# A change to a kernel

A Trainium2 kernel in raw Bass. Each change is traced through the code before it is run; then its result is given, and at the end why.

## The inputs

From the reference program:

~~~python
kernel_name = 'mk_lm_tower_d2_tok_ids2048_r4_e3a833'
~~~

The reference program's inputs, by name, type and shape:

~~~text
x: int32 [8, 512]
L0_tok_emb_table: float32 [50257, 128]
L0_tok_conv_w: float32 [128, 128, 3]
L0_tok_conv_b: float32 [128]
L0_tok_spos0: float32 [128, 128]
L0_tok_spos1: float32 [128, 128]
L0_attn_wq: float32 [512, 512]
L0_attn_wk: float32 [128, 512]
L0_attn_wv: float32 [128, 512]
L0_attn_wo: float32 [512, 512]
L0_ffn_ln_gamma: float32 [512]
L0_ffn_ln_beta: float32 [512]
L0_ffn_spline_bases: float32 [64, 8, 16]
L0_ffn_spline_slopes: float32 [64, 8, 16]
L0_ffn_output_scale: float32 [64]
L1_attn_W_qkv: float32 [1536, 512]
L1_attn_b_qkv: float32 [1536]
L1_attn_W_out: float32 [512, 512]
L1_attn_b_out: float32 [512]
L1_ffn_gate_w: float32 [512, 8]
L1_ffn_w1: float32 [8, 512, 256]
L1_ffn_b1: float32 [8, 256]
L1_ffn_w2: float32 [8, 256, 512]
L1_ffn_b2: float32 [8, 512]
L1_ffn_shared_w1: float32 [512, 512]
L1_ffn_shared_b1: float32 [512]
L1_ffn_shared_w2: float32 [512, 512]
L1_ffn_shared_b2: float32 [512]
~~~

## The kernel

This version passes the check below. Parts that the changes do not touch are left out, as marked.

~~~python
from contextlib import ExitStack
import numpy as np
import concourse.bass as bass
from concourse import mybir
F32 = mybir.dt.float32
F32R = mybir.dt.float32r
BF16 = mybir.dt.bfloat16
U32 = mybir.dt.uint32
ALU = mybir.AluOpType
ACT = mybir.ActivationFunctionType
AX = mybir.AxisListType
ds = bass.ds
P = 128
B = 8
T = 512
D = T
NT = T // P
E_CH = 128
TAPS = 3
EPS = 1e-5
NTILE, SLICE, GRID = 64, 8, 16
NCLUSTER = 8
BIG = 1e30
H0, G0, DH0 = 32, 4, 16
H1, DH1 = 16, 32
E, HID = 8, 256
LOOKUP = 2 * SLICE * GRID + 3
# ... lines 28 to 55 left out
def flat(ap):
    return ap.rearrange("p a n -> p (a n)")
class Attention:
    def __init__(self, nc, ctx, name, heads, dh, shared_keys, q_planes, k_planes):
# ... lines 60 to 64 left out
        def sem(n):
            return ctx.enter_context(nc.semaphore(f"{name}_{n}"))
        self.stored = sem("qk_stored")
# ... lines 68 to 86 left out
    def units(self, b, gp, x):
        return (b * self.pairs + gp) * 32 + x + 1
    def copies(self, b, gp, x):
        return (b * self.pairs + gp) * 16 + x // 4 * 2 + x % 2 + 1
    def groups(self, b, gp, x):
        return (b * self.pairs + gp) * 2 + x // 16 + 1
    def copied(self, x):
        return self.copied_v if x % 4 >= 2 else self.copied_a
def load_heads(sp, at, b, gp):
    for g2 in range(2):
        it = b * at.pairs + gp
        sp.wait_ge(at.qk_free, it * 2 + g2 + 1)
        for n, (qp, kp) in enumerate(((0, 0), (0, 1), (1, 0))):
            rows = slice(n * at.dh, (n + 1) * at.dh)
            heads = (gp * 2 + g2) * 4
            sp.dma_start(at.q[g2][rows].bitcast(F32), at.q_planes[ds(b * 2 + qp, 1), ds(heads, 4)]
                         .rearrange("a h d s -> d (a h) s")).then_inc(at.loaded[g2], 16)
            keys = gp * 2 + g2 if at.shared else heads
            sp.dma_start(at.k[g2][rows].bitcast(F32), at.k_planes[ds(b * 2 + kp, 1), ds(keys, at.nk)]
                         .rearrange("a h d s -> d (a h) s")).then_inc(at.loaded[g2], 16)
# ... lines 107 to 170 left out
def attend_act(act, at, ps, b, gp, first, steps):
    for s in steps:
        x = s
        if x < 32:
            g2, j, i = x // 16, x % 16 // 4, x % 4
            act.wait_ge(at.max, at.units(b, gp, x))
            if not first or x >= 4:
                act.wait_ge(at.probs_t, at.units(b, gp, x - 4))
            act.activation(at.p[i][:, 0:(i + 1) * P], ps[i][:, 0:(i + 1) * P], ACT.Exp,
                           bias=at.mx[:, x % 8:x % 8 + 1], scale=1.0,
                           accum_out=at.sums[:, g2, i, j:j + 1]).then_inc(at.probs, 1)
        x = s - 4
        if x < 32 and x % 4 < 2 and (not first or x >= 0):
            act.wait_ge(at.probs_t, at.units(b, gp, x))
            if not first or x >= 4:
                act.wait_ge(at.pv, at.units(b, gp, x - 4))
            act.copy(at.pt[x % 4][:, 0:(x % 4 + 1) * P],
                     ps[4 + x % 2][:, 0:(x % 4 + 1) * P]).then_inc(at.copied_a, 1)
def over_pairs(eng, at, steps):
    steps(0, True, range(32))
    if at.pairs > 2:
        with eng.Fori(1, at.pairs) as gp:
            steps(gp, False, range(32))
    else:
        steps(1, False, range(32))
    steps(at.pairs - 1, False, range(32, 40))
def carry_wait(eng, carried):
    eng.sem_inc(carried, 1)
class Norm:
    def __init__(self, ctx, nc, name, per):
        self.per = per
        self.carried = ctx.enter_context(nc.semaphore(f"{name}_carried"))
        self.var = ctx.enter_context(nc.semaphore(f"{name}_var"))
        self.rstd = ctx.enter_context(nc.semaphore(f"{name}_rstd"))
# ... lines 205 to 209 left out
def norm_dve(dve, link, nm, x, out, b, k):
    for t in range(NT):
        last = dve.bn_stats(nm.stats[:, t], x[:, t])
    link(last)
    carry_wait(dve, nm.carried)
    for t in range(NT):
        last = dve.bn_aggr(nm.mv[:, t], nm.stats[:, t])
    link(last)
    dve.tensor_scalar(nm.ve[:], nm.mv[:, :, 1], EPS, None, ALU.add).then_inc(nm.var, 1)
    dve.wait_ge(nm.rstd, b * nm.per + k + 1)
    for t in range(NT):
        last = dve.tensor_scalar(out[:, t], x[:, t], nm.mv[:, t, 0:1], nm.r[:, t:t + 1], ALU.subtract, ALU.mult)
    return last
def norm_pool(pool, nm, power, b, k):
    pool.wait_ge(nm.var, b * nm.per + k + 1)
    pool.tensor_tensor(nm.r[:], nm.ve[:], power[:, 0:NT], ALU.pow).then_inc(nm.rstd, 1)
def chain(eng, sem, base, done):
    def link(ins):
        done[0] += 1
        ins.then_inc(sem, 1)
        eng.wait_ge(sem, base + done[0])
    return link
def phase_one(nc, keep, a, scratch):
    with ExitStack() as ctx:
        def sb(name, shape, dt=F32):
            return ctx.enter_context(nc.sbuf_tensor("a_" + name, shape, dt))
        def sem(name):
            return ctx.enter_context(nc.semaphore("a_" + name))
        ps = [ctx.enter_context(nc.psum_tensor(f"a_ps{i}", [P, T], F32)) for i in range(8)]
        at = Attention(nc, ctx, "a_at", H0, DH0, True, scratch["q0"], scratch["k0"])
# ... lines 240 to 314 left out
        tok_ready = sem("tok_ready")
# ... lines 316 to 334 left out
        o_psum = sem("o_psum")
        xn_ready = sem("xn_ready")
        hn_ready = sem("hn_ready")
        hn_out = sem("hn_out")
# ... lines 339 to 341 left out
        h_used = sem("h_used")
        dve_chain = sem("dve_chain")
        DVE_STEPS = 24
        with nc.Block() as block:
            @block.sync
            def _(sp):
                sp.dma_start(ids[:], a["ids"]).then_inc(ids_in, 16)
                for n, (_, c, w) in enumerate(wparts):
                    sp.dma_start(raw[:, :, c:c + w], a[("wq", "wk", "wv", "wo")[n]]).then_inc(raw_in, 16)
                loads = [(square, a["c_square"]), (pe_t, a["c_pe"]), (convw, a["convw"]), (spos, a["spos"]),
                         (slopes, a["slopes_rows"]),
                         (small, a["c_small"].partition_broadcast(P)), (convb, a["convb"].partition_broadcast(P)),
                         (gamma, a["gamma"].partition_broadcast(P)), (beta, a["beta"].partition_broadcast(P))]
                for to, of in loads:
                    sp.dma_start(to[:], of).then_inc(consts, 16)
                assert len(loads) == 9
                with sp.Fori(0, B) as b:
                    for m in range(NT + 1):
                        sp.wait_ge(qlo_ready, b * 5 + m + 1)
                        for plane, half in enumerate((qh, ql)):
                            to = (scratch["q0"][ds(b * 2 + plane, 1), m * 8:(m + 1) * 8] if m < NT
                                  else scratch["k0"][ds(b * 2 + plane, 1)])
                            sp.dma_start(to.rearrange("a h d s -> (a h d) s"), half[:, m].bitcast(F32)).then_inc(at.stored, 16)
                    sp.wait_ge(at.stored, b * 160 + 160)
                    load_heads(sp, at, b, 0)
                    with sp.Fori(1, at.pairs) as gp:
                        load_heads(sp, at, b, gp)
                    sp.wait_ge(hn_ready, b + 1)
                    sp.dma_start(scratch["h1"][ds(b, 1)].rearrange("a p n -> (a p) n"),
                                 hn[:].rearrange("p t n -> p (t n)")).then_inc(hn_out, 16)
                sp.wait_ge(hn_out, B * 16)
            @block.gpsimd
            def _(pool):
                pool.memset(power[:], -0.5).then_inc(pool_set, 1)
                pool.wait_ge(pool_set, 1)
                pool.wait_ge(ids_in, 16)
                pool.wait_ge(consts, 9 * 16)
                with pool.Fori(0, B) as b:
                    pool.wait_ge(tok_ready, b * 2)
                    pool.tensor_copy(ids_now[:], ids[:, ds(b * NT, NT)]).then_inc(ids_set, 1)
                    pool.wait_ge(ids_set, b + 1)
                    carry_wait(pool, pool_carried)
                    for t in range(NT):
                        pool.indirect_dma_start(
                            out=emb[:, t], out_offset=None, in_=a["table"],
                            in_offset=bass.IndirectOffsetOnAxis(ap=ids_now[:, t:t + 1], axis=0)).then_inc(emb_in, 16)
                    for k in range(2):
                        norm_pool(pool, nm, power, b, k)
                    pool.wait_ge(xn_ready, b + 1)
                    pool.wait_ge(hn_out, b * 16)
                    pool.tensor_tensor(hn[:], h[:], x[:], ALU.add).then_inc(hn_ready, 1)
                    norm_pool(pool, nm, power, b, 2)
                    pool.wait_ge(xn2_ready, b + 1)
                    pool.tensor_tensor(xf[:], xf[:], gamma[:].unsqueeze(1).to_broadcast([P, NT, D]), ALU.mult).then_inc(xf_ready, 1)
                    pool.wait_ge(xf_ready, b * 2 + 1)
                    pool.tensor_tensor(xf[:], xf[:], beta[:].unsqueeze(1).to_broadcast([P, NT, D]), ALU.add).then_inc(xf_ready, 1)
            @block.scalar
            def _(act):
                act.wait_ge(raw_in, 64)
                for w, c, n in wparts:
                    act.activation(w[:], raw[:, :, c:c + n], ACT.Sign).then_inc(w_ready, 1)
                act.wait_ge(ssum_ready, 1)
                act.activation(ssign[:], ssum[:], ACT.Sign).then_inc(ssign_ready, 1)
                act.wait_ge(bf_ready, 5)
                with act.Fori(0, B) as b:
                    for z in range(2):
                        act.wait_ge(tmx_ready, b * 2 + z + 1)
                        if z == 0:
                            act.wait_ge(h_used, b)
                        for t in range(NT):
                            last = act.activation(texp[:, t], tok[z][:, t], ACT.Exp, bias=tmx[:, t:t + 1], scale=1.0,
                                                  accum_out=tsum[:, t:t + 1])
                        last.then_inc(texp_ready, 1)
                        act.wait_ge(tok_t, b * 2 + z + 1)
                        if z == 0:
                            act.copy(xpad[:, TAPS - 1:], ps[0][:]).then_inc(xpad_ready, 1)
                        act.copy(h[:, 2 * z], ps[0][:]).then_inc(h_built, 1)
                        act.wait_ge(ext_psum, b * 2 + z + 1)
                        act.copy(h[:, 2 * z + 1], ps[2][:]).then_inc(h_built, 1)
                    def upper(k):
                        for c in range(NT):
                            act.wait_ge(xt_psum, b * 8 + k * 4 + c + 1)
                            act.copy(xh[:, c], ps[c][:]).then_inc(hi_ready, 1)
                    upper(0)
                    act.wait_ge(at.stored, b * 160)
                    for m in range(NT + 1):
                        act.wait_ge(q_psum, b * 5 + m + 1)
                        act.activation(qh[:, m], ps[(4 + m) % 8][:], ACT.Copy,
                                       scale=wscale[:, 4:5] if m < NT else wscale[:, 1:2]).then_inc(qhi_ready, 1)
                    over_pairs(act, at, lambda gp, first, steps: attend_act(act, at, ps, b, gp, first, steps))
                    upper(1)
                    act.wait_ge(xf_ready, b * 2 + 2)
                    act.activation(sg[:], xf[:], ACT.Sign).then_inc(sg_ready, 1)
            @block.vector
            def _(dve):
                dve.memset(xpad[:, 0:TAPS - 1], 0.0).then_inc(bf_ready, 1)
                dve.memset(keep["best"][:], -BIG).then_inc(bf_ready, 1)
                dve.wait_ge(consts, 9 * 16)
                dve.tensor_copy(ident_b[:], ident).then_inc(bf_ready, 1)
# ... lines 441 to 459 left out
                with dve.Fori(0, B) as b:
                    steps = [0]
                    link = chain(dve, dve_chain, b * DVE_STEPS, steps)
                    for z in range(2):
                        if z == 0:
                            dve.wait_ge(emb_in, b * 64 + 64)
                            dve.scalar_tensor_tensor(tok[0][:], emb[:], float(np.sqrt(np.float32(E_CH))), pe_t[:],
                                                     ALU.mult, ALU.add).then_inc(tok_ready, 1)
                        else:
                            dve.wait_ge(conv_psum, b + 1)
                            dve.tensor_tensor(tok[1][:], ps[3][:].rearrange("p (t c) -> p t c", t=NT),
                                              convb[:].unsqueeze(1).to_broadcast([P, NT, P]), ALU.add).then_inc(tok_ready, 1)
                        dve.wait_ge(tok_ready, b * 2 + z + 1)
                        dve.tensor_reduce(tmx[:], tok[z][:], AX.X, ALU.max, negate=True).then_inc(tmx_ready, 1)
                        dve.wait_ge(texp_ready, b * 2 + z + 1)
                        link(dve.reciprocal(trs[:], tsum[:]))
# ... lines 476 to 530 left out
                        last = dve.tensor_reduce(cmax[:, k], cand[:, k].rearrange("p t n -> p n t"), AX.X, ALU.max)
                    link(last)
                    dve.tensor_tensor(keep["best"][:], keep["best"][:], cmax[:], ALU.max).then_inc(h_used, 1)
                    dve.wait_ge(h_used, b + 1)
                    assert steps[0] == DVE_STEPS
            @block.tensor
            def _(pe):
# ... lines 538 to 548 left out
                with pe.Fori(0, B) as b:
                    def turn(to, of, ready):
                        for t in range(NT):
                            last = pe.transpose(to[:, t * P:(t + 1) * P], of[:, t], ident)
                        last.then_inc(ready, 1)
                    pe.wait_ge(h_used, b)
                    for z in range(2):
                        pe.wait_ge(tok_ready, b * 2 + z + 1)
                        if z == 1:
                            pe.wait_ge(h_built, b * 4 + 2)
                        turn(ps[0], tok[z], tok_t)
# ... lines 560 to 570 left out
                    def turn_rows():
                        for c in range(NT):
                            for t in range(NT):
                                last = pe.transpose(ps[c][:, t * P:(t + 1) * P], x[:, t, c * P:(c + 1) * P], ident)
                            last.then_inc(xt_psum, 1)
                    def product(out, left, right, k):
                        for c in range(NT):
                            pe.wait_ge(lo_ready, b * 8 + k * 4 + c + 1)
                            for half, hf in enumerate((xh, xl)):
                                last = pe.matmul(out, left(hf, c), right(hf, c), start=(c + half == 0), stop=(c == NT - 1 and half == 1))
                        return last
# ... lines 582 to 599 left out
def phase_two(nc, keep, a, scratch):
    with ExitStack() as ctx:
        def sb(name, shape, dt=F32):
            return ctx.enter_context(nc.sbuf_tensor("b_" + name, shape, dt))
        def sem(name):
            return ctx.enter_context(nc.semaphore("b_" + name))
        ps = [ctx.enter_context(nc.psum_tensor(f"b_ps{i}", [P, T], F32)) for i in range(8)]
        at = Attention(nc, ctx, "b_at", H1, DH1, False, scratch["q1"], scratch["k1"])
# ... lines 608 to 610 left out
        NCELL = SLICE * GRID
        QK_SCALE = [float(DH1) ** -0.5, 1.0]
# ... lines 613 to 619 left out
        wqkv = sb("wqkv", [P, NT, 3 * D])
        wout = sb("wout", [P, NT, D])
# ... lines 622 to 661 left out
        spread = sem("spread")
        x_ready = sem("x_ready")
        xt_psum = sem("xt_psum")
        xt_even = sem("xt_even")
        xt_odd = sem("xt_odd")
# ... lines 667 to 673 left out
        o_psum = sem("o_psum")
        h2_ready = sem("h2_ready")
        h2_out = sem("h2_out")
        tile_stored = sem("tile_stored")
        dve_chain = sem("dve_chain")
        DVE_STEPS = 28
        with nc.Block() as block:
            @block.sync
            def _(sp):
                loads = [(square[:], a["c_square"]), (rope[:], a["c_rope"]), (wqkv[:], a["wqkv"]), (wout[:], a["wout"]),
                         (lookup[:, 0:2 * NCELL], a["splines"]), (lookup[:, 2 * NCELL + 2:], a["output_scale"]),
                         (small[:], a["c_small"].partition_broadcast(P)), (bqkv[:], a["bqkv"].partition_broadcast(P)),
                         (bout[:], a["bout"].partition_broadcast(P))]
                for to, of in loads:
                    sp.dma_start(to, of).then_inc(consts, 16)
                assert len(loads) == 9
                with sp.Fori(0, B) as b:
                    sp.wait_ge(h2_ready, b * 4)
                    sp.dma_start(h[:].rearrange("p t n -> p (t n)"),
                                 scratch["h1"][ds(b, 1)].rearrange("a p n -> (a p) n")).then_inc(h_in, 16)
                    for t in range(NT):
                        for s in range(2):
                            sp.wait_ge(qlo_ready, b * 8 + t * 2 + s + 1)
                            for plane, half in enumerate((half_h, half_l)):
                                to = scratch["q1" if s == 0 else "k1"][ds(b * 2 + plane, 1)]
                                sp.dma_start(to.rearrange("a (c h) d s -> (h d) (a c) s", c=4)[:, :, t * P:(t + 1) * P],
                                             half[s][:].bitcast(F32)).then_inc(at.stored, 16)
                        sp.wait_ge(at.stored, b * 256 + (t + 1) * 64)
                        sp.sem_inc(tile_stored, 1)
                    with sp.Fori(0, at.pairs) as gp:
                        load_heads(sp, at, b, gp)
                    sp.wait_ge(h2_ready, b * 4 + 4)
                    sp.dma_start(scratch["h2"][ds(b, 1)].rearrange("a p n -> (a p) n"),
                                 h2[:].rearrange("p t n -> p (t n)")).then_inc(h2_out, 16)
                sp.wait_ge(h2_out, B * 16)
            @block.gpsimd
            def _(pool):
                pool.memset(power[:], -0.5).then_inc(pool_set, 1)
                pool.wait_ge(pool_set, 1)
                pool.wait_ge(consts, 9 * 16)
                with pool.Fori(0, B) as b:
                    pool.wait_ge(delta_ready, b + 1)
                    pool.wait_ge(h2_out, b * 16)
                    for t in range(NT):
                        pool.tensor_tensor(h2[:, t].rearrange("p (n s) -> p n s", s=SLICE),
                                           oh[:, t].unsqueeze(2).to_broadcast([P, NTILE, SLICE]),
                                           delta[:, t].unsqueeze(1).to_broadcast([P, NTILE, SLICE]), ALU.mult).then_inc(spread, 1)
                    pool.wait_ge(h_in, b * 16 + 16)
                    pool.wait_ge(spread, b * 5 + 4)
                    pool.tensor_tensor(h2[:], h2[:], h[:], ALU.add).then_inc(spread, 1)
                    norm_pool(pool, nm, power, b, 0)
                    for t in range(NT):
                        pool.wait_ge(qkv_taken, b * 8 + t * 2 + 1)
                        src = qk[:].rearrange("p (n two d) -> p n two d", two=2, d=DH1 // 2)
                        dst = qk_sin[:].rearrange("p (n two d) -> p n two d", two=2, d=DH1 // 2)
                        for half in range(2):
                            pool.tensor_tensor(dst[:, :, half], src[:, :, 1 - half],
                                               rope[:, 1, t, half * 16:(half + 1) * 16].unsqueeze(1).to_broadcast([P, 2 * H1, 16]),
                                               ALU.mult).then_inc(rot_ready, 1)
                        pool.wait_ge(rope_ready, b * 4 + t + 1)
            @block.scalar
            def _(act):
                act.wait_ge(ready, 2)
                with act.Fori(0, B) as b:
                    act.wait_ge(oht_psum, b + 1)
                    act.copy(oht[:], ps[0][0:NTILE, :]).then_inc(oht_ready, 1)
                    for t in range(NT):
                        act.wait_ge(look_psum, b * 4 + t + 1)
                        act.copy(look[:, t], ps[1 + t][:, 0:LOOKUP]).then_inc(look_ready, 1)
                    def turned(k):
                        for c in (0, 2):
                            act.wait_ge(xt_psum, b * 8 + k * 4 + c + 1)
                            act.copy(xt[:, c], ps[c][:]).then_inc(xt_even, 1)
                    turned(0)
                    for t in range(NT):
                        for s in range(2):
                            act.wait_ge(qkt_psum, b * 8 + t * 2 + s + 1)
                            if s == 0:
                                act.wait_ge(tile_stored, b * 4 + t)
                            act.activation(half_h[s][:], ps[4 + s][:].rearrange("p (c n) -> p c n", c=4), ACT.Copy,
                                           scale=QK_SCALE[s]).then_inc(qhi_ready, 1)
                    over_pairs(act, at, lambda gp, first, steps: attend_act(act, at, ps, b, gp, first, steps))
                    turned(1)
            @block.vector
            def _(dve):
                dve.wait_ge(consts, 9 * 16)
                dve.tensor_copy(ident_b[:], ident).then_inc(ready, 1)
                dve.tensor_copy(mask_b[:], causal).then_inc(ready, 1)
                dve.wait_ge(best_t, 2)
# ... lines 763 to 765 left out
                with dve.Fori(0, B) as b:
                    steps = [0]
                    link = chain(dve, dve_chain, b * DVE_STEPS, steps)
                    dve.wait_ge(spread, b * 5)
                    dve.tensor_copy(xs[:], keep["slice"][:, ds(b * NT, NT)])
                    dve.tensor_copy(oh[:], keep["onehot"][:, ds(b * NT, NT)]).then_inc(oh_ready, 1)
                    dve.wait_ge(look_ready, b * 4 + 4)
# ... lines 773 to 798 left out
                    link(dve.tensor_tensor(u16[:], u16[:], bs[:, 0], ALU.add))
                    dve.tensor_tensor(delta[:], u16[:].rearrange("p (t s) -> p t s", t=NT),
                                      scale.unsqueeze(2).to_broadcast([P, NT, SLICE]), ALU.mult).then_inc(delta_ready, 1)
                    dve.wait_ge(spread, b * 5 + 5)
                    norm_dve(dve, link, nm, h2, x, b, 0).then_inc(x_ready, 1)
                    def turned(k):
                        for c in (1, 3):
                            dve.wait_ge(xt_psum, b * 8 + k * 4 + c + 1)
                            dve.tensor_copy(xt[:, c], ps[c][:]).then_inc(xt_odd, 1)
                    turned(0)
                    for t in range(NT):
# ... lines 810 to 825 left out
                    for t in range(NT):
                        dve.wait_ge(o_psum, b * 4 + t + 1)
                        link(dve.tensor_tensor(h2[:, t], ps[4 + t][:], h2[:, t], ALU.add))
                        dve.tensor_tensor(h2[:, t], h2[:, t], bout[:], ALU.add).then_inc(h2_ready, 1)
                    assert steps[0] == DVE_STEPS
            @block.tensor
            def _(pe):
                pe.wait_ge(consts, 9 * 16)
                for k in range(2):
                    pe.transpose(ps[k][0:NTILE, 0:P], keep["best"][:, k], ident).then_inc(best_t, 1)
                pe.wait_ge(lookup_ready, 2)
                pe.wait_ge(ready, 2)
                pe.sem_inc(at.qk_free, 2)
                with pe.Fori(0, B) as b:
                    pe.wait_ge(oh_ready, b + 1)
                    carry_wait(pe, pe_carried)
                    for t in range(NT):
                        last = pe.transpose(ps[0][0:NTILE, t * P:(t + 1) * P], oh[:, t], ident)
                    last.then_inc(oht_psum, 1)
                    pe.wait_ge(oht_ready, b + 1)
                    pe.wait_ge(h2_ready, b * 4)
                    for t in range(NT):
                        pe.matmul(ps[1 + t][:, 0:LOOKUP], oht[:, t * P:(t + 1) * P], lookup[:],
                                  start=True, stop=True).then_inc(look_psum, 1)
                    def turn_rows():
                        for c in range(NT):
                            for t in range(NT):
                                last = pe.transpose(ps[c][:, t * P:(t + 1) * P], x[:, t, c * P:(c + 1) * P], ident)
                            last.then_inc(xt_psum, 1)
                    def product(out, t, w, k):
                        for c in range(NT):
                            pe.wait_ge(xt_odd if c % 2 else xt_even, b * 4 + k * 2 + c // 2 + 1)
                            last = pe.matmul(out, xt[:, c, t * P:(t + 1) * P], w(c), start=(c == 0), stop=(c == NT - 1))
                        return last
                    pe.wait_ge(look_ready, b * 4 + 4)
                    pe.wait_ge(x_ready, b + 1)
                    turn_rows()
                    for t in range(NT):
                        if t == 0:
                            pe.wait_ge(xt_odd, b * 4 + 2)
                            pe.wait_ge(xt_even, b * 4 + 2)
                        else:
                            pe.wait_ge(qkv_taken, b * 8 + t * 2)
                        for s in range(3):
                            last = product(ps[1 + s][:], t, lambda c: wqkv[:, c, s * D:(s + 1) * D], 0)
                        last.then_inc(qkv_psum, 1)
                        pe.wait_ge(rope_ready, b * 4 + t + 1)
                        for s in range(2):
                            if t > 0:
                                pe.wait_ge(qlo_ready, b * 8 + t * 2 + s - 1)
                            for c in range(NT):
                                last = pe.transpose(ps[4 + s][:, c * P:(c + 1) * P], qk_cos[:, s * D + c * P:s * D + (c + 1) * P], ident)
                            last.then_inc(qkt_psum, 1)
                    pe.wait_ge(qlo_ready, b * 8 + 8)
                    over_pairs(pe, at, lambda gp, first, steps: attend_pe(pe, at, ps, v, ident, ident_b[:], mask_b[:], b, gp, first, steps))
                    pe.wait_ge(at.normed, b * at.pairs * 2 + at.pairs * 2)
                    turn_rows()
                    for t in range(NT):
                        product(ps[4 + t][:], t, lambda c: wout[:, c], 1).then_inc(o_psum, 1)
def phase_three(nc, a, scratch, out):
    with ExitStack() as ctx:
        def sb(name, shape, dt=F32):
            return ctx.enter_context(nc.sbuf_tensor("m_" + name, shape, dt))
        def sem(name):
            return ctx.enter_context(nc.semaphore("m_" + name))
        ps = [ctx.enter_context(nc.psum_tensor(f"m_ps{i}", [P, T], F32)) for i in range(8)]
# ... lines 892 to 930 left out
        xt_even = sem("xt_even")
        xt_odd = sem("xt_odd")
# ... lines 933 to 944 left out
        y_ready = sem("y_ready")
        y_out = sem("y_out")
        dve_chain = sem("dve_chain")
        DVE_STEPS = 12
        NH = 2 * E + NT
        NG = 2 * E
        with nc.Block() as block:
            @block.sync
            def _(sp):
                loads = [(ident[:], a["c_square"]), (pick[:], a["c_pick"]), (earlier[:].rearrange("p a b -> p (a b)"), a["c_earlier"].partition_broadcast(P)),
                         (gate_w[:], a["gate_w"]), (w1[:], a["w1"]), (w2[:], a["w2"]), (s1[:], a["s1"]), (s2[:], a["s2"]),
                         (b1[:], a["b1"]), (b2[0:E], a["b2"]), (b2[E:E + 1], a["sb2"])]
                for to, of in loads:
                    sp.dma_start(to, of).then_inc(consts, 16)
                assert len(loads) == 11
                with sp.Fori(0, B) as b:
                    sp.wait_ge(y_ready, b * 4)
                    sp.dma_start(h[0][:].rearrange("p t n -> p (t n)"),
                                 scratch["h2"][ds(b, 1)].rearrange("a p n -> (a p) n")).then_inc(h_in, 16)
                    sp.wait_ge(y_ready, b * 4 + 4)
                    sp.dma_start(out[ds(b, 1)].rearrange("a (t p) n -> p (a t) n", p=P), y[:]).then_inc(y_out, 16)
                sp.wait_ge(y_out, B * 16)
            @block.gpsimd
            def _(pool):
                pool.memset(power[:], -0.5).then_inc(pool_set, 1)
                pool.memset(euler[:], float(np.e)).then_inc(pool_set, 1)
                pool.wait_ge(pool_set, 2)
                with pool.Fori(0, B) as b:
                    norm_pool(pool, nm, power, b, 0)
                    pool.wait_ge(shifted_ready, b + 1)
                    pool.tensor_tensor(expo[:], euler[:], shifted[:], ALU.pow).then_inc(expo_ready, 1)
            @block.scalar
            def _(act):
                act.wait_ge(consts, 11 * 16)
                with act.Fori(0, B) as b:
                    for c in (0, 2):
                        act.wait_ge(xt_psum, b * 4 + c + 1)
                        act.copy(xt[:, c], ps[4 + c][:]).then_inc(xt_even, 1)
                    for n in range(NH):
                        act.wait_ge(hid_psum, b * NH + n + 1)
                        if n >= 3:
                            act.wait_ge(hid_used, b * NH + n - 2)
                        act.activation(act_out[n % 3][:], ps[4 + n % 2][:], ACT.Gelu, bias=b1[:, n:n + 1],
                                       scale=1.0).then_inc(hid_ready, 1)
            @block.vector
            def _(dve):
                dve.memset(gates_t[:], 1.0).then_inc(ones_set, 1)
                dve.wait_ge(ones_set, 1)
                dve.wait_ge(consts, 11 * 16)
                with dve.Fori(0, B) as b:
                    steps = [0]
                    link = chain(dve, dve_chain, b * DVE_STEPS, steps)
                    dve.wait_ge(h_in, b * 16 + 16)
                    norm_dve(dve, link, nm, h[0], x, b, 0).then_inc(x_ready, 1)
                    for c in (1, 3):
                        dve.wait_ge(xt_psum, b * 4 + c + 1)
                        dve.tensor_copy(xt[:, c], ps[4 + c][:]).then_inc(xt_odd, 1)
                    dve.wait_ge(logit_psum, b + 1)
                    link(dve.tensor_copy(logits[:], ps[4][:, 0:NT * E].rearrange("p (t e) -> p t e", t=NT)))
                    link(dve.tensor_reduce(best[:], logits[:], AX.X, ALU.max))
                    dve.tensor_tensor(shifted[:], logits[:], best[:].unsqueeze(2).to_broadcast([P, NT, E]),
                                      ALU.subtract).then_inc(shifted_ready, 1)
                    mine = logits[:].unsqueeze(3).to_broadcast([P, NT, E, E])
                    theirs = logits[:].unsqueeze(2).to_broadcast([P, NT, E, E])
                    dve.tensor_tensor(above[:].rearrange("p (t e) f -> p t e f", t=NT), theirs, mine, ALU.is_gt)
                    link(dve.tensor_tensor(equal[:].rearrange("p (t e) f -> p t e f", t=NT), theirs, mine, ALU.is_equal))
                    link(dve.tensor_tensor(equal[:].rearrange("p (t e) f -> p t (e f)", t=NT),
                                           equal[:].rearrange("p (t e) f -> p t (e f)", t=NT),
                                           earlier[:].rearrange("p e f -> p (e f)").unsqueeze(1).to_broadcast([P, NT, E * E]), ALU.mult))
                    link(dve.tensor_tensor(above[:], above[:], equal[:], ALU.add))
                    link(dve.tensor_reduce(rank[:], above[:], AX.X, ALU.add))
                    link(dve.tensor_scalar(chosen[:], rank[:], 2.0, None, ALU.is_lt))
                    dve.wait_ge(expo_ready, b + 1)
                    link(dve.tensor_tensor(gates[:].rearrange("p t e -> p (t e)"), expo[:].rearrange("p t e -> p (t e)"), chosen[:], ALU.mult))
                    link(dve.tensor_reduce(total[:], gates[:], AX.X, ALU.add))
                    link(dve.reciprocal(rtotal[:], total[:]))
                    dve.tensor_tensor(gates[:], gates[:], rtotal[:].unsqueeze(2).to_broadcast([P, NT, E]), ALU.mult).then_inc(gates_ready, 1)
                    dve.wait_ge(gates_psum, b + 1)
                    dve.tensor_copy(gates_t[0:E, :], ps[5][0:E, :]).then_inc(gates_t_ready, 1)
                    for n in range(NG):
                        dve.wait_ge(gate_psum, b * E + n // 2 + 1)
                        dve.wait_ge(hid_ready, b * NH + n + 1)
                        if n >= 3:
                            dve.wait_ge(hid_used, b * NH + n - 2)
                        dve.tensor_tensor(gated[n % 3][:], ps[6 + n // 2 % 2][:], act_out[n % 3][:], ALU.mult).then_inc(gated_ready, 1)
                    dve.wait_ge(y_out, b * 16)
                    dve.wait_ge(y_psum, b + 1)
                    for t in range(NT):
                        dve.tensor_tensor(y[:, t], ps[t][:], h[0][:, t], ALU.add).then_inc(y_ready, 1)
                    assert steps[0] == DVE_STEPS
            @block.tensor
            def _(pe):
                pe.wait_ge(ones_set, 1)
                pe.wait_ge(consts, 11 * 16)
                with pe.Fori(0, B) as b:
                    pe.wait_ge(x_ready, b + 1)
                    for c in range(NT):
                        for t in range(NT):
                            last = pe.transpose(ps[4 + c][:, t * P:(t + 1) * P], x[:, t, c * P:(c + 1) * P], ident[:, 0])
                        last.then_inc(xt_psum, 1)
                    pe.wait_ge(xt_even, b * 2 + 2)
                    pe.wait_ge(xt_odd, b * 2 + 2)
                    for t in range(NT):
                        for c in range(NT):
                            last = pe.matmul(ps[4][:, t * E:(t + 1) * E], xt[:, c, t * P:(t + 1) * P], gate_w[:, c],
                                             start=(c == 0), stop=(c == NT - 1))
                    last.then_inc(logit_psum, 1)
                    pe.wait_ge(gates_ready, b + 1)
                    carry_wait(pe, pe_carried)
                    for t in range(NT):
                        last = pe.transpose(ps[5][0:E, t * P:(t + 1) * P], gates[:, t], ident[:, 0])
                    last.then_inc(gates_psum, 1)
                    pe.wait_ge(gates_t_ready, b + 1)
                    pe.wait_ge(y_ready, b * 4)
                    def hidden(n):
                        if n % 2 == 0 and n < NG:
                            if n >= 4:
                                pe.wait_ge(gated_ready, b * NG + n - 2)
                            pe.matmul(ps[6 + n // 2 % 2][:], pick[:, n // 2 * P:(n // 2 + 1) * P], gates_t[0:E, :],
                                      start=True, stop=True).then_inc(gate_psum, 1)
                        if n >= 2:
                            pe.wait_ge(hid_ready, b * NH + n - 1)
                        for c in range(NT):
                            w = w1[:, c, n * P:(n + 1) * P] if n < NG else s1[:, c, (n - NG) * P:(n - NG + 1) * P]
                            last = pe.matmul(ps[4 + n % 2][:], w, xt[:, c], start=(c == 0), stop=(c == NT - 1))
                        last.then_inc(hid_psum, 1)
                    def output(n):
                        if n < NG:
                            pe.wait_ge(gated_ready, b * NG + n + 1)
                        else:
                            pe.wait_ge(hid_ready, b * NH + n + 1)
                        for t in range(NT):
                            left = (gated if n < NG else act_out)[n % 3][:, t * P:(t + 1) * P]
                            right = w2[:, n] if n < NG else s2[:, n - NG]
                            last = pe.matmul(ps[t][:], left, right, start=False, stop=(n == NH - 1))
                        last.then_inc(hid_used, 1)
                        return last
                    for t in range(NT):
                        pe.matmul(ps[t][:], gates_t[:, t * P:(t + 1) * P], b2[:], start=True, stop=False)
                    hidden(0)
                    for n in range(1, NH):
                        hidden(n)
                        output(n - 1)
                    output(NH - 1)
                    pe.matmul(ps[7][:, 0:P], ident[:, 0], ident[:, 0], start=True, stop=True).then_inc(y_psum, 1)
def program(nc, a, out):
    def dram(name, shape):
        return nc.dram_tensor(name, shape, F32).ap()
# ... lines 1093 to 1097 left out
    with ExitStack() as ctx:
        keep = {n: ctx.enter_context(nc.sbuf_tensor("keep_" + n, s, F32)) for n, s in (
# ... lines 1100 to 1107 left out
    def rows(w):
        return w.reshape(-1, P, w.shape[-1]).transpose(1, 0, 2)
# ... lines 1110 to 1134 left out
def kernel(**inputs):
# ... lines 1136 to 1140 left out
    a = {n[3:]: nc.dram_tensor(n, v.shape, mybir.dt.from_np(v.dtype), kind="ExternalInput").ap() for n, v in arrays.items()}
    out = nc.dram_tensor("out", (B, D, T), F32, kind="ExternalOutput").ap()
# ... lines 1143 to 1145 left out
~~~

## The check

Each version is built for the chip and then run in the instruction-level simulator with its race detector on. The run must end, and the outputs must be finite and agree with the reference within bounds. A version can fail by a data race, a semaphore race, a deadlock, NaN or inf, wrong values, a read of memory that it has not written, or a refusal by the build. The simulator fills memory that was never written with NaN and refuses most reads of bytes that still belong to an earlier tile.

## Change 1, to the kernel above

~~~diff
--- before.py
+++ after.py
@@ -345,6 +345,8 @@
         with nc.Block() as block:
             @block.sync
             def _(sp):
+                sp.sem_inc(at.stored, 1)
+                sp.sem_inc(hn_out, 1)
                 sp.dma_start(ids[:], a["ids"]).then_inc(ids_in, 16)
                 for n, (_, c, w) in enumerate(wparts):
                     sp.dma_start(raw[:, :, c:c + w], a[("wq", "wk", "wv", "wo")[n]]).then_inc(raw_in, 16)
@@ -362,14 +364,14 @@
                             to = (scratch["q0"][ds(b * 2 + plane, 1), m * 8:(m + 1) * 8] if m < NT
                                   else scratch["k0"][ds(b * 2 + plane, 1)])
                             sp.dma_start(to.rearrange("a h d s -> (a h d) s"), half[:, m].bitcast(F32)).then_inc(at.stored, 16)
-                    sp.wait_ge(at.stored, b * 160 + 160)
+                    sp.wait_ge(at.stored, b * 160 + 160 + 1)
                     load_heads(sp, at, b, 0)
                     with sp.Fori(1, at.pairs) as gp:
                         load_heads(sp, at, b, gp)
                     sp.wait_ge(hn_ready, b + 1)
                     sp.dma_start(scratch["h1"][ds(b, 1)].rearrange("a p n -> (a p) n"),
                                  hn[:].rearrange("p t n -> p (t n)")).then_inc(hn_out, 16)
-                sp.wait_ge(hn_out, B * 16)
+                sp.wait_ge(hn_out, B * 16 + 1)
             @block.gpsimd
             def _(pool):
                 pool.memset(power[:], -0.5).then_inc(pool_set, 1)
@@ -377,7 +379,7 @@
                 pool.wait_ge(ids_in, 16)
                 pool.wait_ge(consts, 9 * 16)
                 with pool.Fori(0, B) as b:
-                    pool.wait_ge(tok_ready, b * 2)
+                    pool.wait_ge(tok_ready, b * 2 + 1)
                     pool.tensor_copy(ids_now[:], ids[:, ds(b * NT, NT)]).then_inc(ids_set, 1)
                     pool.wait_ge(ids_set, b + 1)
                     carry_wait(pool, pool_carried)
@@ -388,7 +390,7 @@
                     for k in range(2):
                         norm_pool(pool, nm, power, b, k)
                     pool.wait_ge(xn_ready, b + 1)
-                    pool.wait_ge(hn_out, b * 16)
+                    pool.wait_ge(hn_out, b * 16 + 1)
                     pool.tensor_tensor(hn[:], h[:], x[:], ALU.add).then_inc(hn_ready, 1)
                     norm_pool(pool, nm, power, b, 2)
                     pool.wait_ge(xn2_ready, b + 1)
@@ -407,7 +409,7 @@
                     for z in range(2):
                         act.wait_ge(tmx_ready, b * 2 + z + 1)
                         if z == 0:
-                            act.wait_ge(h_used, b)
+                            act.wait_ge(h_used, b + 1)
                         for t in range(NT):
                             last = act.activation(texp[:, t], tok[z][:, t], ACT.Exp, bias=tmx[:, t:t + 1], scale=1.0,
                                                   accum_out=tsum[:, t:t + 1])
@@ -423,7 +425,7 @@
                             act.wait_ge(xt_psum, b * 8 + k * 4 + c + 1)
                             act.copy(xh[:, c], ps[c][:]).then_inc(hi_ready, 1)
                     upper(0)
-                    act.wait_ge(at.stored, b * 160)
+                    act.wait_ge(at.stored, b * 160 + 1)
                     for m in range(NT + 1):
                         act.wait_ge(q_psum, b * 5 + m + 1)
                         act.activation(qh[:, m], ps[(4 + m) % 8][:], ACT.Copy,
@@ -434,6 +436,8 @@
                     act.activation(sg[:], xf[:], ACT.Sign).then_inc(sg_ready, 1)
             @block.vector
             def _(dve):
+                dve.sem_inc(tok_ready, 1)
+                dve.sem_inc(h_used, 1)
                 dve.memset(xpad[:, 0:TAPS - 1], 0.0).then_inc(bf_ready, 1)
                 dve.memset(keep["best"][:], -BIG).then_inc(bf_ready, 1)
                 dve.wait_ge(consts, 9 * 16)
@@ -469,7 +473,7 @@
                             dve.wait_ge(conv_psum, b + 1)
                             dve.tensor_tensor(tok[1][:], ps[3][:].rearrange("p (t c) -> p t c", t=NT),
                                               convb[:].unsqueeze(1).to_broadcast([P, NT, P]), ALU.add).then_inc(tok_ready, 1)
-                        dve.wait_ge(tok_ready, b * 2 + z + 1)
+                        dve.wait_ge(tok_ready, b * 2 + z + 1 + 1)
                         dve.tensor_reduce(tmx[:], tok[z][:], AX.X, ALU.max, negate=True).then_inc(tmx_ready, 1)
                         dve.wait_ge(texp_ready, b * 2 + z + 1)
                         link(dve.reciprocal(trs[:], tsum[:]))
@@ -531,7 +535,7 @@
                         last = dve.tensor_reduce(cmax[:, k], cand[:, k].rearrange("p t n -> p n t"), AX.X, ALU.max)
                     link(last)
                     dve.tensor_tensor(keep["best"][:], keep["best"][:], cmax[:], ALU.max).then_inc(h_used, 1)
-                    dve.wait_ge(h_used, b + 1)
+                    dve.wait_ge(h_used, b + 1 + 1)
                     assert steps[0] == DVE_STEPS
             @block.tensor
             def _(pe):
@@ -551,9 +555,9 @@
                         for t in range(NT):
                             last = pe.transpose(to[:, t * P:(t + 1) * P], of[:, t], ident)
                         last.then_inc(ready, 1)
-                    pe.wait_ge(h_used, b)
+                    pe.wait_ge(h_used, b + 1)
                     for z in range(2):
-                        pe.wait_ge(tok_ready, b * 2 + z + 1)
+                        pe.wait_ge(tok_ready, b * 2 + z + 1 + 1)
                         if z == 1:
                             pe.wait_ge(h_built, b * 4 + 2)
                         turn(ps[0], tok[z], tok_t)
@@ -680,6 +684,8 @@
         with nc.Block() as block:
             @block.sync
             def _(sp):
+                for credited in (at.stored, h2_out, tile_stored):
+                    sp.sem_inc(credited, 1)
                 loads = [(square[:], a["c_square"]), (rope[:], a["c_rope"]), (wqkv[:], a["wqkv"]), (wout[:], a["wout"]),
                          (lookup[:, 0:2 * NCELL], a["splines"]), (lookup[:, 2 * NCELL + 2:], a["output_scale"]),
                          (small[:], a["c_small"].partition_broadcast(P)), (bqkv[:], a["bqkv"].partition_broadcast(P)),
@@ -688,7 +694,7 @@
                     sp.dma_start(to, of).then_inc(consts, 16)
                 assert len(loads) == 9
                 with sp.Fori(0, B) as b:
-                    sp.wait_ge(h2_ready, b * 4)
+                    sp.wait_ge(h2_ready, b * 4 + 1)
                     sp.dma_start(h[:].rearrange("p t n -> p (t n)"),
                                  scratch["h1"][ds(b, 1)].rearrange("a p n -> (a p) n")).then_inc(h_in, 16)
                     for t in range(NT):
@@ -698,28 +704,29 @@
                                 to = scratch["q1" if s == 0 else "k1"][ds(b * 2 + plane, 1)]
                                 sp.dma_start(to.rearrange("a (c h) d s -> (h d) (a c) s", c=4)[:, :, t * P:(t + 1) * P],
                                              half[s][:].bitcast(F32)).then_inc(at.stored, 16)
-                        sp.wait_ge(at.stored, b * 256 + (t + 1) * 64)
+                        sp.wait_ge(at.stored, b * 256 + (t + 1) * 64 + 1)
                         sp.sem_inc(tile_stored, 1)
                     with sp.Fori(0, at.pairs) as gp:
                         load_heads(sp, at, b, gp)
-                    sp.wait_ge(h2_ready, b * 4 + 4)
+                    sp.wait_ge(h2_ready, b * 4 + 4 + 1)
                     sp.dma_start(scratch["h2"][ds(b, 1)].rearrange("a p n -> (a p) n"),
                                  h2[:].rearrange("p t n -> p (t n)")).then_inc(h2_out, 16)
-                sp.wait_ge(h2_out, B * 16)
+                sp.wait_ge(h2_out, B * 16 + 1)
             @block.gpsimd
             def _(pool):
+                pool.sem_inc(spread, 1)
                 pool.memset(power[:], -0.5).then_inc(pool_set, 1)
                 pool.wait_ge(pool_set, 1)
                 pool.wait_ge(consts, 9 * 16)
                 with pool.Fori(0, B) as b:
                     pool.wait_ge(delta_ready, b + 1)
-                    pool.wait_ge(h2_out, b * 16)
+                    pool.wait_ge(h2_out, b * 16 + 1)
                     for t in range(NT):
                         pool.tensor_tensor(h2[:, t].rearrange("p (n s) -> p n s", s=SLICE),
                                            oh[:, t].unsqueeze(2).to_broadcast([P, NTILE, SLICE]),
                                            delta[:, t].unsqueeze(1).to_broadcast([P, NTILE, SLICE]), ALU.mult).then_inc(spread, 1)
                     pool.wait_ge(h_in, b * 16 + 16)
-                    pool.wait_ge(spread, b * 5 + 4)
+                    pool.wait_ge(spread, b * 5 + 4 + 1)
                     pool.tensor_tensor(h2[:], h2[:], h[:], ALU.add).then_inc(spread, 1)
                     norm_pool(pool, nm, power, b, 0)
                     for t in range(NT):
@@ -749,13 +756,14 @@
                         for s in range(2):
                             act.wait_ge(qkt_psum, b * 8 + t * 2 + s + 1)
                             if s == 0:
-                                act.wait_ge(tile_stored, b * 4 + t)
+                                act.wait_ge(tile_stored, b * 4 + t + 1)
                             act.activation(half_h[s][:], ps[4 + s][:].rearrange("p (c n) -> p c n", c=4), ACT.Copy,
                                            scale=QK_SCALE[s]).then_inc(qhi_ready, 1)
                     over_pairs(act, at, lambda gp, first, steps: attend_act(act, at, ps, b, gp, first, steps))
                     turned(1)
             @block.vector
             def _(dve):
+                dve.sem_inc(h2_ready, 1)
                 dve.wait_ge(consts, 9 * 16)
                 dve.tensor_copy(ident_b[:], ident).then_inc(ready, 1)
                 dve.tensor_copy(mask_b[:], causal).then_inc(ready, 1)
@@ -766,7 +774,7 @@
                 with dve.Fori(0, B) as b:
                     steps = [0]
                     link = chain(dve, dve_chain, b * DVE_STEPS, steps)
-                    dve.wait_ge(spread, b * 5)
+                    dve.wait_ge(spread, b * 5 + 1)
                     dve.tensor_copy(xs[:], keep["slice"][:, ds(b * NT, NT)])
                     dve.tensor_copy(oh[:], keep["onehot"][:, ds(b * NT, NT)]).then_inc(oh_ready, 1)
                     dve.wait_ge(look_ready, b * 4 + 4)
@@ -799,7 +807,7 @@
                     link(dve.tensor_tensor(u16[:], u16[:], bs[:, 0], ALU.add))
                     dve.tensor_tensor(delta[:], u16[:].rearrange("p (t s) -> p t s", t=NT),
                                       scale.unsqueeze(2).to_broadcast([P, NT, SLICE]), ALU.mult).then_inc(delta_ready, 1)
-                    dve.wait_ge(spread, b * 5 + 5)
+                    dve.wait_ge(spread, b * 5 + 5 + 1)
                     norm_dve(dve, link, nm, h2, x, b, 0).then_inc(x_ready, 1)
                     def turned(k):
                         for c in (1, 3):
@@ -843,7 +851,7 @@
                         last = pe.transpose(ps[0][0:NTILE, t * P:(t + 1) * P], oh[:, t], ident)
                     last.then_inc(oht_psum, 1)
                     pe.wait_ge(oht_ready, b + 1)
-                    pe.wait_ge(h2_ready, b * 4)
+                    pe.wait_ge(h2_ready, b * 4 + 1)
                     for t in range(NT):
                         pe.matmul(ps[1 + t][:, 0:LOOKUP], oht[:, t * P:(t + 1) * P], lookup[:],
                                   start=True, stop=True).then_inc(look_psum, 1)
@@ -852,9 +860,8 @@
                             for t in range(NT):
                                 last = pe.transpose(ps[c][:, t * P:(t + 1) * P], x[:, t, c * P:(c + 1) * P], ident)
                             last.then_inc(xt_psum, 1)
-                    def product(out, t, w, k):
+                    def product(out, t, w):
                         for c in range(NT):
-                            pe.wait_ge(xt_odd if c % 2 else xt_even, b * 4 + k * 2 + c // 2 + 1)
                             last = pe.matmul(out, xt[:, c, t * P:(t + 1) * P], w(c), start=(c == 0), stop=(c == NT - 1))
                         return last
                     pe.wait_ge(look_ready, b * 4 + 4)
@@ -867,7 +874,7 @@
                         else:
                             pe.wait_ge(qkv_taken, b * 8 + t * 2)
                         for s in range(3):
-                            last = product(ps[1 + s][:], t, lambda c: wqkv[:, c, s * D:(s + 1) * D], 0)
+                            last = product(ps[1 + s][:], t, lambda c: wqkv[:, c, s * D:(s + 1) * D])
                         last.then_inc(qkv_psum, 1)
                         pe.wait_ge(rope_ready, b * 4 + t + 1)
                         for s in range(2):
@@ -880,8 +887,10 @@
                     over_pairs(pe, at, lambda gp, first, steps: attend_pe(pe, at, ps, v, ident, ident_b[:], mask_b[:], b, gp, first, steps))
                     pe.wait_ge(at.normed, b * at.pairs * 2 + at.pairs * 2)
                     turn_rows()
-                    for t in range(NT):
-                        product(ps[4 + t][:], t, lambda c: wout[:, c], 1).then_inc(o_psum, 1)
+                    pe.wait_ge(xt_odd, b * 4 + 4)
+                    pe.wait_ge(xt_even, b * 4 + 4)
+                    for t in range(NT):
+                        product(ps[4 + t][:], t, lambda c: wout[:, c]).then_inc(o_psum, 1)
 def phase_three(nc, a, scratch, out):
     with ExitStack() as ctx:
         def sb(name, shape, dt=F32):
@@ -951,6 +960,7 @@
         with nc.Block() as block:
             @block.sync
             def _(sp):
+                sp.sem_inc(y_out, 1)
                 loads = [(ident[:], a["c_square"]), (pick[:], a["c_pick"]), (earlier[:].rearrange("p a b -> p (a b)"), a["c_earlier"].partition_broadcast(P)),
                          (gate_w[:], a["gate_w"]), (w1[:], a["w1"]), (w2[:], a["w2"]), (s1[:], a["s1"]), (s2[:], a["s2"]),
                          (b1[:], a["b1"]), (b2[0:E], a["b2"]), (b2[E:E + 1], a["sb2"])]
@@ -958,12 +968,12 @@
                     sp.dma_start(to, of).then_inc(consts, 16)
                 assert len(loads) == 11
                 with sp.Fori(0, B) as b:
-                    sp.wait_ge(y_ready, b * 4)
+                    sp.wait_ge(y_ready, b * 4 + 1)
                     sp.dma_start(h[0][:].rearrange("p t n -> p (t n)"),
                                  scratch["h2"][ds(b, 1)].rearrange("a p n -> (a p) n")).then_inc(h_in, 16)
-                    sp.wait_ge(y_ready, b * 4 + 4)
+                    sp.wait_ge(y_ready, b * 4 + 4 + 1)
                     sp.dma_start(out[ds(b, 1)].rearrange("a (t p) n -> p (a t) n", p=P), y[:]).then_inc(y_out, 16)
-                sp.wait_ge(y_out, B * 16)
+                sp.wait_ge(y_out, B * 16 + 1)
             @block.gpsimd
             def _(pool):
                 pool.memset(power[:], -0.5).then_inc(pool_set, 1)
@@ -988,6 +998,7 @@
                                        scale=1.0).then_inc(hid_ready, 1)
             @block.vector
             def _(dve):
+                dve.sem_inc(y_ready, 1)
                 dve.memset(gates_t[:], 1.0).then_inc(ones_set, 1)
                 dve.wait_ge(ones_set, 1)
                 dve.wait_ge(consts, 11 * 16)
@@ -1027,7 +1038,7 @@
                         if n >= 3:
                             dve.wait_ge(hid_used, b * NH + n - 2)
                         dve.tensor_tensor(gated[n % 3][:], ps[6 + n // 2 % 2][:], act_out[n % 3][:], ALU.mult).then_inc(gated_ready, 1)
-                    dve.wait_ge(y_out, b * 16)
+                    dve.wait_ge(y_out, b * 16 + 1)
                     dve.wait_ge(y_psum, b + 1)
                     for t in range(NT):
                         dve.tensor_tensor(y[:, t], ps[t][:], h[0][:, t], ALU.add).then_inc(y_ready, 1)
@@ -1055,7 +1066,7 @@
                         last = pe.transpose(ps[5][0:E, t * P:(t + 1) * P], gates[:, t], ident[:, 0])
                     last.then_inc(gates_psum, 1)
                     pe.wait_ge(gates_t_ready, b + 1)
-                    pe.wait_ge(y_ready, b * 4)
+                    pe.wait_ge(y_ready, b * 4 + 1)
                     def hidden(n):
                         if n % 2 == 0 and n < NG:
                             if n >= 4:
~~~

### Trace

1. The diff, hunk by hunk.
   - Phase one, sync: `at.stored` and `hn_out` each get `sem_inc(..., 1)`. The waits `b * 160 + 160` and `B * 16` gain 1.
   - Phase one, gpsimd: the `tok_ready` and `hn_out` waits gain 1.
   - Phase one, scalar: the `h_used` and `at.stored` waits gain 1.
   - Phase one, vector: credits of 1 on `tok_ready` and `h_used`, and its own waits on both gain 1.
   - Phase one, tensor: the `h_used` and `tok_ready` waits gain 1.
   - Phase two: sync credits `at.stored`, `h2_out` and `tile_stored`; gpsimd credits `spread`; vector credits `h2_ready`. Their waits gain 1 on all five queues.
   - Phase two, tensor: `product` loses its `k` argument and its per-`c` wait. Two waits at `b * 4 + 4` are added before the output products.
   - Phase three: credits on `y_out` (sync) and `y_ready` (vector); their waits gain 1.

2. `tok_ready`. Dve runs `dve.sem_inc(tok_ready, 1)` first, then two increments per batch. At b=0 pool waits for 1, which is the credit. Dve's z=0 addition makes 2 and its wait is 0+0+1+1 = 2; z=1 makes 3 and the wait is 3. At b=1 pool waits for 3, meaning both additions of b=0 are done. At b=7 it waits for 15 = 1 + 14. PE's waits have the same numbers. Could a later increment satisfy the first pool wait? The z=0 addition needs `emb_in`, which pool's gathers give only after that wait, so no.

3. `h_used`. The credit makes 1 and each batch end adds 1. Act and PE wait for `b + 1`: 1 at b=0, 2 at b=1, 8 at b=7, the last being after seven batch ends. Dve's tail waits for `b + 1 + 1`, which is 2 at b=0. The old gate, "b batches ended", is kept exactly.

4. `at.stored` in phase one. Ten DMAs of 16 per batch give 160, plus the credit. Act waits for 1, 161, ..., 1121; sync waits for 161, 321, ..., 1281. Could a partial completion of a later DMA fill act's count of 161? At b=0 only ten DMAs exist, and sync waits for 161 before `load_heads`, so the sum is exactly 161 only when all have landed. DMAs of b=1 need `qlo_ready` above 5, and act's `qh` for b=1 comes after its own wait. No other source can supply the count.

5. Does the odd base harm a DMA semaphore? The Trainium skill's DMA page gives the rule that such a semaphore be 0 at first DMA use and waited at multiples of 16, and that only the full 16 means landed. Here the first DMA finds 1. The arithmetic keeps the meaning: each wait is 1 plus the full sum, so a missing engine's +1 leaves the count one short. The credit is made by sync ahead of every DMA it issues, so it can never stand in for a late engine. The departure from that rule remains as a risk that the printed code cannot settle; numerically every wait still demands full completion.

6. `hn_out`. Pool waits for `b * 16 + 1`: 1, then 17, up to 113. Sync's store needs `hn_ready >= b + 1`, made by pool after the wait, so at most b stores exist at that point. The end wait is 129 = 128 + 1, all eight stores. `h2_out` and `y_out` have the same shape: pool's wait precedes the `spread` work that leads to `h2_ready`, dve's `y_out` wait precedes the `y_ready` increments, and both ends wait for 129.

7. Phase two's `at.stored` and `tile_stored`. Four DMAs per tile make 64. At b=0 sync waits for 65, 129, 193, 257, and at b=1, t=0 for 321 = 256 + 64 + 1. The `tile_stored` credit gives 1, and after tile t of b=0 it is t+2. Act waits for t+1, so tiles 0..t-1 are stored before `half_h` is rewritten. At b=7, t=3 it waits for 32, with 31 tiles before it plus the credit. The gate is unchanged.

8. `spread`. Pool credits 1, then adds 5 per batch. Dve first waits for 1, then after the sum for 6; pool's inner wait is 5 = credit + four products. At b=1: 6, 10, 11. Pool's products wait on `delta_ready`, which dve gives after its first `spread` wait, so that wait cannot be passed by a wrong increment.

9. `h2_ready`. Dve credits 1 and adds 4 per batch. Sync waits for 1 then 5; PE waits for 1 at b=0, 5 at b=1. The b=0 increments need `o_psum` from PE and `h_in` through pool, so both first waits see only the credit. `y_ready` in phase three: sync 1 and 5, PE 1, then 5 and 9 at b=1; its increments follow `y_psum` and `h_in`. Both check out.

10. Can a credit be missed or blocked? Each stands at the head of its queue's body, ahead of any wait, and other waiters only need a count of 1. The later engine increments come from the crediting queue itself or from DMAs it issued. Sync, vector and gpsimd already perform `sem_inc` elsewhere (`tile_stored`, `carry_wait`), so the form is in use on those queues. No wait cycle is added.

11. The removed waits in `product`, first use. Do the QKV products read `xt` too early? At t=0 PE waits for `xt_odd >= b * 4 + 2` and `xt_even >= b * 4 + 2`: two copies each, c=1,3 and c=0,2. The removed waits asked at most that. Those same waits free banks 1 to 3, which the products write over the transposes. Trips t=1..3 and s=1,2 come later on the PE queue, and `xt` is next rewritten only after the second `turn_rows`.

12. Second use. After `turn_rows()` PE now waits for `b * 4 + 4` on both. Copies per batch are two from `turned(0)` and two from `turned(1)`, so at b=0 each reaches 4, at b=1 it reaches 8, and at b=7 it reaches 32. Act and dve make them on `xt_psum` alone after attention, needing nothing from the products, so there is no hang. The wait is earlier and stronger than before. Both calls and the definition now agree on three arguments.

13. Left-out lines (parts of the dve and PE bodies, `Attention.__init__`, attend_pe, attend_dve) may contain further waits on credited names; that is not visible, and every printed wait on them moved by 1.

14. Weighing: no printed count changes its gate, the first waits see only credits, and the removed waits are covered. The riskiest access is the output product's read of `xt`, closed by `pe.wait_ge(xt_odd, b * 4 + 4)` and `pe.wait_ge(xt_even, b * 4 + 4)`. The residue is the DMA semaphores' non-zero start and unseen waits. The forecast is a pass.

Verdict before the run: it passes the check (chance of passing: 85 in 100).

### Result

The version passed the check.

## Why change 1 passed

A near version deadlocked:

~~~text
DeadlockException: Deadlock detected!
simulate(): machine quiescent with 10 timeline(s) still parked — deadlock:
  Core 0: SP waits for an instruction of its own.
  The program has branches, so an instruction said to be still to come may never run.
  Core 0: SP is stuck at I-3017 (EventSemaphore, just before kernel.py:705): b_at_qk_stored (Sem160) is 65 and must be >= 128. SP I-2999 (DMACopy, kernel.py:705) adds 16 on each pass of its loop, and SP is stuck in that loop at I-3017; 15 more instructions would add to it.
[cut]
~~~

From that version to this one:

~~~diff
--- before.py
+++ after.py
@@ -705,5 +705,5 @@
                                 sp.dma_start(to.rearrange("a (c h) d s -> (h d) (a c) s", c=4)[:, :, t * P:(t + 1) * P],
                                              half[s][:].bitcast(F32)).then_inc(at.stored, 16)
-                        sp.wait_ge(at.stored, b * 256 + (t + 1 + 1) * 64)
+                        sp.wait_ge(at.stored, b * 256 + (t + 1) * 64 + 1)
                         sp.sem_inc(tile_stored, 1)
                     with sp.Fori(0, at.pairs) as gp:
@@ -861,7 +861,6 @@
                                 last = pe.transpose(ps[c][:, t * P:(t + 1) * P], x[:, t, c * P:(c + 1) * P], ident)
                             last.then_inc(xt_psum, 1)
-                    def product(out, t, w, k):
+                    def product(out, t, w):
                         for c in range(NT):
-                            pe.wait_ge(xt_odd if c % 2 else xt_even, b * 4 + k * 2 + c // 2 + 1)
                             last = pe.matmul(out, xt[:, c, t * P:(t + 1) * P], w(c), start=(c == 0), stop=(c == NT - 1))
                         return last
@@ -876,5 +875,5 @@
                             pe.wait_ge(qkv_taken, b * 8 + t * 2)
                         for s in range(3):
-                            last = product(ps[1 + s][:], t, lambda c: wqkv[:, c, s * D:(s + 1) * D], 0)
+                            last = product(ps[1 + s][:], t, lambda c: wqkv[:, c, s * D:(s + 1) * D])
                         last.then_inc(qkv_psum, 1)
                         pe.wait_ge(rope_ready, b * 4 + t + 1)
@@ -889,6 +888,8 @@
                     pe.wait_ge(at.normed, b * at.pairs * 2 + at.pairs * 2)
                     turn_rows()
-                    for t in range(NT):
-                        product(ps[4 + t][:], t, lambda c: wout[:, c], 1).then_inc(o_psum, 1)
+                    pe.wait_ge(xt_odd, b * 4 + 4)
+                    pe.wait_ge(xt_even, b * 4 + 4)
+                    for t in range(NT):
+                        product(ps[4 + t][:], t, lambda c: wout[:, c]).then_inc(o_psum, 1)
 def phase_three(nc, a, scratch, out):
     with ExitStack() as ctx:
~~~

The change adds one credit to several semaphores and one to each printed wait on them, so every gate keeps its meaning. The place that could most easily break is the per-tile wait of phase two's sync queue, where the same queue both issues the stores and waits for them. The line is `sp.wait_ge(at.stored, b * 256 + (t + 1) * 64 + 1)`. At b=0, t=0 four DMAs of 16 have been issued, so the count can reach 1 + 64 = 65, and 65 is what the wait asks.

The near version wrote `(t + 1 + 1) * 64` there: the one went inside the factor and asked for 128. Its message shows `b_at_qk_stored` at 65 with `must be >= 128`. The next stores come after the wait on the same queue, so SP "waits for an instruction of its own". The rule, from code and message, is that a queue cannot wait for increments which only its own later instructions make.

The dropped waits in `product` are covered: `b * 4 + 2` on both semaphores precedes the t=0 products, and `b * 4 + 4` precedes the output products.

The trace in hindsight. The forecast was right. Step 7 decided it: 65, 129, 193, 257 and then 321 recount correctly against four DMAs per tile, and 65 is the value in the near version's message. Steps 11 and 12 close the removed waits; the counts 4, 8 and 32 are right.

Step 10 is false where it says "other waiters only need a count of 1": other waiters need more in later trips, for instance act's 1121 on `at.stored`.

Step 13 rested on left-out lines; the pass settles that no unseen wait fails the check. Step 5's doubt about a DMA semaphore that starts at 1 is settled for the simulator only; on the chip it is not run.

To carry over. When a semaphore gets a starting credit, recompute every wait on it as credit plus increments already issued, and check that the one is added outside any multiplied term, above all where a queue waits for its own DMAs inside a loop.
